# A change to a kernel

A Trainium2 kernel in raw Bass. Each change is traced through the code before it is run; then its result is given, and at the end why.

## The inputs

From the reference program:

~~~python
kernel_name = 'mk_audio_tower_d2_tok_audfeat768_r4_24239d'
~~~

The reference program's inputs, by name, type and shape:

~~~text
x: float32 [4, 64, 750]
L0_tok_w_t3: float32 [1, 4, 3]
L0_tok_b_t3: float32 [1]
L0_tok_w_c3: float32 [1, 4, 3]
L0_tok_b_c3: float32 [1]
L0_tok_w_t5: float32 [1, 4, 5]
L0_tok_b_t5: float32 [1]
L0_tok_w_c5: float32 [1, 4, 5]
L0_tok_b_c5: float32 [1]
L0_tok_w_t7: float32 [1, 4, 7]
L0_tok_b_t7: float32 [1]
L0_tok_w_c7: float32 [1, 4, 7]
L0_tok_b_c7: float32 [1]
L0_attn_Wq: float32 [192, 192]
L0_attn_Wk: float32 [192, 192]
L0_attn_Wv: float32 [192, 192]
L0_attn_Wo: float32 [192, 192]
L0_ffn_norm_w: float32 [192]
L0_ffn_router_w: float32 [8, 192]
L0_ffn_gate_w: float32 [8, 384, 192]
L0_ffn_up_w: float32 [8, 384, 192]
L0_ffn_down_w: float32 [8, 192, 384]
L1_attn_wq: float32 [192, 768]
L1_attn_wk: float32 [192, 768]
L1_attn_wv: float32 [192, 768]
L1_attn_wproj: float32 [768, 192]
L1_attn_bproj: float32 [192]
L1_attn_rk_v: float32 [30, 64]
L1_attn_rk_h: float32 [30, 64]
L1_attn_rv_v: float32 [30, 64]
L1_attn_rv_h: float32 [30, 64]
L1_ffn_Ws: float32 [192, 8]
L1_ffn_bs: float32 [8]
L1_ffn_W1: float32 [8, 192, 768]
L1_ffn_b1: float32 [8, 768]
L1_ffn_W2: float32 [8, 768, 192]
L1_ffn_b2: float32 [8, 192]
~~~

## The kernel

This version passes the check below. Parts that the changes do not touch are left out, as marked.

~~~python
import itertools
import numpy as np
import concourse.bass as bass
from concourse import mybir
from contextlib import ExitStack
F32 = mybir.dt.float32
F32R = mybir.dt.float32r
I32 = mybir.dt.int32
U32 = mybir.dt.uint32
ALU = mybir.AluOpType
ACT = mybir.ActivationFunctionType
AX = mybir.AxisListType
B, D, L = 4, 64, 750
KS = (3, 5, 7)
E = len(KS) * D
CH, P = 6, 125
NT = B * CH
H0, FEAT = 12, 16
EPS = 1e-5
HALF = L // 2
# ... lines 21 to 65 left out
class Chain:
    def __init__(self, eng, sem):
        self.eng, self.sem, self.n = eng, sem, 0
    def __call__(self, ins):
        self.n += 1
        ins.then_inc(self.sem, 1)
        self.eng.wait_ge(self.sem, self.n)
class Stage:
    def __init__(self, nc):
        self.nc, self.stack, self.all = nc, ExitStack(), []
    def enter_context(self, semaphore):
        self.all.append(self.stack.enter_context(semaphore))
        return self.all[-1]
# ... lines 79 to 85 left out
def token_mixer_and_attention(nc, keep, A, h, ident, W4):
    ctx = ExitStack()
    with ctx:
        def sb(name, shape, dt=F32):
            return ctx.enter_context(nc.sbuf_tensor(name, shape, dt))
        def sem(name):
            return keep.enter_context(nc.semaphore(name))
# ... lines 93 to 129 left out
        S = sb("S", [128, L])
# ... lines 131 to 149 left out
        ps = [ctx.enter_context(nc.psum_tensor(f"psA{i}", [128, 512], F32)) for i in range(8)]
        s_x, s_w, s_cst = sem("s_x"), sem("s_w"), sem("s_cst")
        s_id = sem("s_id")
        s_a, s_v, s_g = sem("s_a"), sem("s_v"), sem("s_g")
        s_xt, s_xtc = sem("s_xt"), sem("s_xtc")
# ... lines 155 to 165 left out
        s_y, s_yn, s_yt, s_ytc, s_o, s_h = (sem(n) for n in ("s_y", "s_yn", "s_yt", "s_ytc", "s_o", "s_h"))
        block = ctx.enter_context(nc.Block())
        @block.sync
        def _(sp):
            for b in range(B):
                sp.dma_start(xd[:, b, :], A["x"][b]).then_inc(s_x, 16)
            sp.dma_start(wt[:], A["wt"]).then_inc(s_w, 16)
            sp.dma_start(wc[:], A["wc"]).then_inc(s_w, 16)
            sp.dma_start(sel[:], A["sel"]).then_inc(s_w, 16)
            sp.dma_start(selxy[:], A["selxy"]).then_inc(s_w, 16)
            sp.dma_start(merge[:], A["merge"]).then_inc(s_w, 16)
            sp.dma_start(one9[:], A["one9"]).then_inc(s_w, 16)
            sp.dma_start(wo[:], A["Wo0T"].rearrange("(k f) e -> f k e", f=96)).then_inc(s_w, 16)
            sp.wait_ge(s_g, 2)
            for to, k in ((wqk[:, 0], "Wq0T"), (wqk[:, 1], "Wk0T"), (wv, "Wv0T")):
                sp.dma_start(to[:, 0, :], A[k][0:128, :]).then_inc(s_w, 16)
                sp.dma_start(to[0:D, 1, :], A[k][128:E, :]).then_inc(s_w, 16)
# ... lines 183 to 187 left out
            sp.wait_ge(s_w, 208)
# ... lines 189 to 193 left out
        def _(pool):
# ... lines 195 to 218 left out
            for j in range(3):
                pool.wait_ge(s_w4hi, j + 1)
                pool.tensor_tensor(w4[:, j, 1, :], raw[:, j, 0, :], w4[:, j, 0, :].bitcast(F32), ALU.subtract
                                   ).then_inc(s_w4lo, 1)
                pool.wait_ge(s_w4lo, 2 * j + 1)
                pool.tensor_tensor(w4[0:64, j, 3, :], raw[0:64, j, 1, :], w4[0:64, j, 2, :].bitcast(F32), ALU.subtract
# ... lines 225 to 227 left out
        def _(pe):
            pe.wait_ge(s_x, 16 * B)
            pe.wait_ge(s_id, 1)
            for c in range(CH):
                for b in range(B):
# ... lines 233 to 235 left out
                    if g % 8 == 7:
                        last.then_inc(s_xt, 1)
# ... lines 238 to 242 left out
            pe.wait_ge(s_w, 208)
# ... lines 244 to 311 left out
            for b in range(B):
# ... lines 313 to 315 left out
                for f in range(2):
                    for n in range(2):
                        last = nc.tensor.matmul(ps[2 * f + n][0:NF, 0:HALF], sel[:, b, f, :],
                                                (phiT if f == 0 else S)[:, n * HALF:(n + 1) * HALF],
# ... lines 320 to 324 left out
            for t in range(NT + 2):
                if t < NT:
# ... lines 327 to 329 left out
                    nc.tensor.matmul(ps[t % 2][0:P, 0:E + H0], Ft[:, b, c * P:(c + 1) * P], C[:, b, :],
                                     start=True, stop=True).then_inc(s_y, 1)
# ... lines 332 to 350 left out
        def _(act):
            link = Chain(act, s_a)
            for g in range(3):
                act.wait_ge(s_xt, g + 1)
# ... lines 355 to 401 left out
        def _(dve):
# ... lines 403 to 406 left out
            link(v.tensor_reduce(smean[:], xd[:], AX.X, ALU.add))
            v.tensor_scalar(nmean[:], smean[:], -1.0 / L, None, ALU.mult).then_inc(s_mean, 1)
            v.tensor_scalar(statC[:, 0:16:4], smean[:], 1.0 / L, None, ALU.mult)
            v.tensor_reduce(statC[:, 2:16:4], xd[:], AX.X, ALU.max)
            link(v.tensor_reduce(statC[:, 3:16:4], xd[:], AX.X, ALU.min))
            dve.wait_ge(s_xtc, 3)
            xg = xT[:].rearrange("p c b d -> p (c b) d")
            cg = xc[:].rearrange("p c b d -> p (c b) d")
            link(v.tensor_reduce(mtok[:], xg, AX.X, ALU.add))
            link(v.tensor_scalar(mtok[:], mtok[:], 1.0 / D, None, ALU.mult))
            link(v.tensor_tensor(cg, xg, mtok[:].unsqueeze(2).broadcast_to([P, NT, D]), ALU.subtract))
            link(v.tensor_tensor(cg, cg, cg, ALU.mult))
            v.tensor_reduce(m1[:].rearrange("p b c -> p (b c)"), cg, AX.X, ALU.add).then_inc(s_var, 1)
            v.tensor_copy(statT[:, :, 0:16:4], mtok[:].rearrange("p (c b) -> p c b", b=B))
            v.tensor_reduce(statT[:, :, 2:16:4], xT[:], AX.X, ALU.max)
            link(v.tensor_reduce(statT[:, :, 3:16:4], xT[:], AX.X, ALU.min))
# ... lines 423 to 430 left out
            link(v.tensor_tensor(rtc[:, 0, :], rtc[:, 0, :], bm[0:D, 0, :], ALU.subtract))
            v.tensor_tensor(rtc[:, 1, :], rtc[:, 0, :], rtc[:, 0, :], ALU.mult).then_inc(s_usq, 1)
            link(v.tensor_copy(basis[:, :, :, 0], rtc[:, 0, :].rearrange("d (b k) -> d k b", k=3)))
            for k in range(3):
                rows, slot = (slice(0, D), slice(D, 2 * D))[k % 2], k // 2
                for a in range(3):
                    v.tensor_copy(qku[rows, 0, slot, :, 3 * a:3 * a + 3],
                                  basis[:, k, :, a:a + 1].broadcast_to([D, B, 3]))
                    v.tensor_copy(qku[rows, 1, slot, :, 3 * a:3 * a + 3], basis[:, k])
                v.tensor_copy(vu[rows, slot].rearrange("d b i r -> d (b i) r"),
                              basis[:, k, :, :].rearrange("d b i -> d (b i)").unsqueeze(2).broadcast_to([D, 12, NR]))
# ... lines 442 to 448 left out
            link(v.tensor_reduce(m1[:], hm[:], AX.X, ALU.add))
# ... lines 450 to 453 left out
            link(v.tensor_tensor(ag, hg, mg.unsqueeze(2).broadcast_to([P, NT, 3]), ALU.subtract))
            link(v.tensor_tensor(aq[:], ak[:], ak[:], ALU.mult))
            link(v.tensor_reduce(rs[:], aq[:], AX.X, ALU.add))
            dve.wait_ge(s_v0, 1)
            link(v.tensor_reduce(v0[:], ps[3][:, 0:12].rearrange("p (b k) -> p b k", k=3), AX.X, ALU.add))
            link(v.tensor_tensor(rs[:], rs[:], v0[0:P, :].unsqueeze(2).broadcast_to([P, B, CH]), ALU.add))
# ... lines 460 to 467 left out
            def product(out, n, a, src):
                link(v.tensor_tensor(pg[:, :, out:out + n], pg[:, :, 1 + a:2 + a].broadcast_to([P, NT, n]),
# ... lines 470 to 480 left out
            link(v.tensor_reduce(Mx[:], qk[:].rearrange("p (h f) -> p h f", f=FEAT), AX.X, ALU.add))
# ... lines 482 to 484 left out
            link(v.tensor_tensor_scan(S[:], ones[:], phiT[:], 0.0, ALU.mult, ALU.add))
            link(v.tensor_copy(v0[:, 0:1], S[:, L - 1:L]))
            v.tensor_scalar(S[:], S[:], v0[:, 0:1], None, ALU.add).then_inc(s_S, 1)
# ... lines 488 to 491 left out
            for b in range(B):
# ... lines 493 to 495 left out
                for i in range(3):
                    last = v.tensor_tensor(T3[:, i, :].rearrange("r (h e) -> r h e", e=FEAT),
                                           T2[:, b, :].unsqueeze(2).broadcast_to([NR, H0, FEAT]),
# ... lines 499 to 506 left out
            def residual(t):
# ... lines 508 to 511 left out
                v.tensor_tensor(hk, hk, hm[:, b, c, :].unsqueeze(2).broadcast_to([P, 3, D]), ALU.add).then_inc(s_h, 1)
            for t in range(NT):
                dve.wait_ge(s_y, t + 1)
# ... lines 515 to 517 left out
                v.tensor_tensor(yn[:, t % 2, :].rearrange("p (h e) -> p h e", e=FEAT),
                                ps[t % 2][0:P, 0:E].rearrange("p (h e) -> p h e", e=FEAT),
                                rden[:, t % 2, :].unsqueeze(2).broadcast_to([P, H0, FEAT]), ALU.mult).then_inc(s_yn, 1)
                if t >= 2:
                    residual(t - 2)
            residual(NT - 2)
            residual(NT - 1)
            dve.wait_ge(s_h, NT)
NE, SLOT = 8, 128
# ... lines 527 to 532 stand in the diff
ROW_PARTS = (slice(0, 112), slice(112, P))
class Moe:
    def __init__(self, name, top, width, gated):
        self.name, self.top, self.width, self.gated = name, top, width, gated
        self.tiles = (NT * P * top - NE) // SLOT + NE
        self.turns = (self.tiles - 2) // RING
        self.rest = self.tiles - RING * self.turns
# ... lines 540 to 545 stand in the diff
    name, top, S, turns, rest = cfg.name, cfg.top, cfg.tiles, cfg.turns, cfg.rest
    ctx = ExitStack()
    with ctx:
        def sb(n, shape, dt=F32):
            return ctx.enter_context(nc.sbuf_tensor(f"{name}_{n}", shape, dt))
        def sem(n):
            return keep.enter_context(nc.semaphore(f"{name}_{n}"))
        w1 = sb("w1", [128, NE, 4, cfg.cols], F32R)
        w2 = sb("w2", [128, NE, cfg.kc, E])
        wr = sb("wr", [96, 2, NE])
        row = sb("row", [P, E if cfg.gated else NE])
        b2 = None if cfg.gated else sb("b2", [128, NE, E])
# ... lines 558 to 564 stand in the diff
            n = xn
        got = [xn, n]
        posi = sb("posi", [P, 2, top, NT], I32)
        at = sb("at", [P, top, NT], BF16)
        lane = sb("lane", [P, top, NT], BF16)
        num_p = sb("num_p", [P, 1])
        num_t = sb("num_t", [P, top, NT], BF16)
        iott = sb("iott", [P, S], BF16)
        iotl = sb("iotl", [P, SLOT], BF16)
        padrow = sb("padrow", [128, S])
        who = sb("who", [128, 3, S])
        take = sb("take", [128, RING * (turns + 2)], U32)
        give = sb("give", [128, S], U32)
        rows = sb("rows", [128, RING, 2], U32)
# ... lines 579 to 584 left out
        lm = sb("lm", [P, NT])
# ... lines 586 to 589 left out
        pe_ = sb("pe", [P, top, NT])
# ... lines 591 to 593 left out
        iots = sb("iots", [1, S + 2])
# ... lines 595 to 600 left out
        cnt = sb("cnt", [128, NE])
        big = sb("big", [128, NE, NT])
        nt_ = sb("nt", [128, NE])
        cum = sb("cum", [128, NE])
        pos = sb("pos", [P, NT, NE])
        posf = sb("posf", [P, top, NT])
        ecmp = sb("ecmp", [1, S + 2, NE])
# ... lines 608 to 625 stand in the diff
        nH = cfg.width // 384
        psH = ctx.enter_context(nc.psum_tensor(f"{name}_psH", [128, nH, 512], F32))
        psY = ctx.enter_context(nc.psum_tensor(f"{name}_psY", [128, 512], F32))
        s_w, s_r, s_z, s_X, s_cst = sem("w"), sem("r"), sem("z"), sem("X"), sem("cst")
        s_v, s_ln, s_sd, s_n, s_xn = sem("v"), sem("ln"), sem("sd"), sem("n"), sem("xn")
        s_rt, s_rc, s_lg, s_ls, s_ex, s_m, s_rank, s_pos = (sem(k) for k in (
            "rt", "rc", "lg", "ls", "ex", "m", "rank", "pos"))
        s_eid, s_num, s_b, s_who = sem("eid"), sem("num"), sem("b"), sem("who")
        s_col, s_turn = sem("col"), sem("turn")
        s_in = [sem(f"in{j}") for j in range(RING)]
        s_st = [sem(f"st{j}") for j in range(RING)]
        s_w1 = [sem(f"w1_{e}") for e in range(NE)]
        s_wb, s_wh, s_wl = sem("wb"), sem("wh"), sem("wl")
# ... lines 639 to 645 stand in the diff
            sp.dma_start(wr[:], A[f"{name}_wr"]).then_inc(s_r, 16)
            sp.dma_start(row[:], A[f"{name}_row"].partition_broadcast(P)).then_inc(s_r, 16)
            if not cfg.gated:
                sp.dma_start(bias_lo[:].bitcast(F32), A[f"{name}_b1"]).then_inc(s_wb, 16)
# ... lines 650 to 660 stand in the diff
                sp.dma_start(b2[:].rearrange("p x e -> p (x e)"), A[f"{name}_b2"].partition_broadcast(128)
                             ).then_inc(s_w, 16)
                sp.wait_ge(s_z, 3)
# ... lines 664 to 687 stand in the diff
            pool.memset(ones[:], 1.0)
            pool.memset(take[:, S:], 0)
            pool.memset(tri[:], 1.0)
            pool.iota(iotx[:], pattern=[[0, NT], [1, NE]], base=NE, channel_multiplier=0,
                      allow_small_or_imprecise_dtypes=True)
            pool.iota(iot128[:], pattern=[[SLOT, NT]], base=0, channel_multiplier=0,
                      allow_small_or_imprecise_dtypes=True)
            pool.iota(iott[:], pattern=[[1, S]], base=0, channel_multiplier=0,
                      allow_small_or_imprecise_dtypes=True)
            pool.iota(iotl[:], pattern=[[1, SLOT]], base=0, channel_multiplier=0,
                      allow_small_or_imprecise_dtypes=True)
            pool.iota(num_p[:], pattern=[[0, 1]], base=1, channel_multiplier=1, allow_small_or_imprecise_dtypes=True)
            pool.iota(num_t[:], pattern=[[NT, top], [1, NT]], base=0, channel_multiplier=0,
                      allow_small_or_imprecise_dtypes=True)
            pool.iota(padrow[:], pattern=[[SLOT, S]], base=top * NTOK + 1, channel_multiplier=1,
                      allow_small_or_imprecise_dtypes=True)
            pool.iota(iots[:], pattern=[[1, S + 2]], base=0, channel_multiplier=0,
# ... lines 705 to 709 left out
            if not cfg.gated:
# ... lines 711 to 713 left out
            for j in range(RING):
                row0 = top * NTOK + (S + j) * SLOT
                pool.dma_start(Y[row0:row0 + SLOT, :], zero[:]).then_inc(s_st[j], 16)
            pool.wait_ge(s_num, 1)
            pool.tensor_tensor(tile1[:, :, :, 1, :].rearrange("p k t s -> p (k t) s"),
                               tile0[:].rearrange("p k t s -> p (k t) s"),
                               num_t[:].rearrange("p k t -> p (k t)").unsqueeze(2).broadcast_to([P, top * NT, S]),
                               ALU.mult).then_inc(s_who, 1)
            def gather(j):
                pool.indirect_dma_start(out=xg[:, j, :], out_offset=None, in_=X,
# ... lines 724 to 733 stand in the diff
            for j in range(RING):
# ... lines 735 to 741 stand in the diff
                    pool.wait_ge(s_col, 2 * RING * i + (2 * j + 3))
                    pool.sem_inc(s_turn, 1)
                    gather(j)
                    pool.wait_ge(s_y, RING * i + (j + 2))
                    pool.sem_inc(s_turn, 1)
                    scatter(j)
            for j in range(rest):
                pool.wait_ge(s_st[j], 16 * (turns + 1))
            pool.tensor_copy(rows[:, 0:rest, 1], give[:, RING * turns:S]).then_inc(s_col, 1)
            pool.wait_ge(s_col, 2 * RING * turns + 2)
            for j in range(rest):
                pool.wait_ge(s_y, RING * turns + j + 2)
                scatter(j)
            for j in range(RING):
                pool.wait_ge(s_in[j], 16 * (turns + 1))
                pool.wait_ge(s_st[j], 16 * (turns + 1 + (j < rest)))
        @block.tensor
        def _(pe):
# ... lines 760 to 766 left out
            for t in range(NT):
                pe.wait_ge(s_xn if cfg.gated else s_n, t + 1)
                if t >= RING:
                    pe.wait_ge(s_rc, t - RING + 1)
                for k in range(2):
                    last = nc.tensor.transpose(psG[t % 2][0:96, t // 2 % 2, k * P:(k + 1) * P],
                                               xn[:, t, 96 * k:96 * k + 96], ident[0:P, 0:P])
# ... lines 774 to 784 left out
            for k in range(top):
                pe.wait_ge(s_b, k + 1)
                for t in range(NT):
                    last = nc.tensor.matmul(psY[:, 0:2 * S], lane1[:, k, t, :],
                                            tile1[:, k, t, :, :].rearrange("p n s -> p (n s)"),
                                            start=(k == 0 and t == 0), stop=(k == top - 1 and t == NT - 1))
            last.then_inc(s_rank, 1)
            def to_columns(buf):
                nc.tensor.transpose(psX[:, 0:SLOT], xg[:, buf, 0:128], ident[:])
                last = nc.tensor.transpose(psX[0:64, SLOT:2 * SLOT], xg[:, buf, 128:E], ident[:])
                last.then_inc(s_xt, 1)
            def first_products(buf, e):
                half = cfg.cols // 2
                for g in range(2):
                    for x, (m, k) in enumerate(FIRST):
                        tokens, rows_ = xT[:, buf, m, :], 128
                        if k == 3 and not cfg.gated:
                            tokens, rows_ = xB[0:BLO + 1, buf, :], BLO + 1
                        last = nc.tensor.matmul(psG[buf][:, g, 0:half], tokens,
                                                w1[0:rows_, bass.ds(e, 1), k, g * half:(g + 1) * half].rearrange(
# ... lines 805 to 810 stand in the diff
            pe.wait_ge(s_z, 3)
            for j in range(2):
                pe.wait_ge(s_in[j], 16)
                if j:
                    pe.wait_ge(s_xc, 1)
                to_columns(j)
            pe.wait_ge(s_xc, 2)
            pe.sem_inc(s_ht, 1)
            pe.sem_inc(s_c, 1)
# ... lines 820 to 825 stand in the diff
                        pe.wait_ge(s_in[(j + 2) % RING], 16 * i + 16 * (1 + (j + 2) // RING))
                        pe.wait_ge(s_xc, RING * i + (j + 2))
                        to_columns((j + 2) % RING)
                    pe.wait_ge(s_h, RING * i + (j + 2))
                    pe.wait_ge(s_hc, RING * i + (j + 1))
                    for k in range(cfg.kc):
# ... lines 832 to 835 left out
                    if j < ahead + 1:
                        nc.tensor.reg_load(owner[1 - j % 2], eid[0:1, bass.ds(RING * i + (j + 1), 1)])
# ... lines 838 to 840 left out
                    pe.wait_ge(s_y, RING * i + (j + 1))
                    for k in range(cfg.kc):
                        last = nc.tensor.matmul(psY[:, 0:E], hidT[:, k * 128:(k + 1) * 128],
                                                w2[:, bass.ds(here, 1), k, :].rearrange("f o e -> f (o e)"),
                                                start=(k == 0), stop=(k == cfg.kc - 1))
# ... lines 846 to 850 left out
        def _(act):
            act.wait_ge(s_ln, 1)
            nc.scalar.activation(rstd[:], rstd[:], ACT.Sqrt).then_inc(s_sd, 1)
            if cfg.gated:
# ... lines 855 to 861 left out
            if not cfg.gated:
# ... lines 863 to 874 left out
            def columns(buf):
                nc.scalar.activation(xT[:, buf, 0, :], psX[:, 0:SLOT], ACT.Copy)
                if not cfg.gated:
                    nc.scalar.activation(xB[0:64, buf, :], psX[0:64, SLOT:2 * SLOT], ACT.Copy)
                nc.scalar.activation(xT[0:64, buf, 2, :], psX[0:64, SLOT:2 * SLOT], ACT.Copy).then_inc(s_xh, 1)
            for j in range(2):
                act.wait_ge(s_xt, j + 1)
                columns(j)
            def turn(i, count, ahead):
                for j in range(count):
                    if cfg.gated:
# ... lines 886 to 893 left out
                    if j < ahead:
                        act.wait_ge(s_xt, RING * i + (j + 3))
# ... lines 896 to 900 left out
        def _(dve):
# ... lines 902 to 914 left out
            if cfg.gated:
# ... lines 916 to 918 left out
            if cfg.gated:
# ... lines 920 to 922 left out
            for t in range(NT + 1):
                if t < NT:
                    v.tensor_scalar(n[:, t, :], h[:, t, :], mv[:, t, 0:1], rstd[:, t:t + 1], ALU.subtract,
                                    ALU.mult).then_inc(s_n, 1)
                if cfg.gated and t:
                    dve.wait_ge(s_n, t)
                    v.scalar_tensor_tensor(xn[:, t - 1, :], n[:, t - 1, :], msq[:, t - 1:t], row[:], ALU.mult,
                                           ALU.mult).then_inc(s_xn, 1)
            def rest_of_weights(e):
                dve.wait_ge(s_wh, e + 1)
                v.tensor_tensor(w1[:, e, 1, :], w1[:, e, 1, :].bitcast(F32), w1[:, e, 0, :].bitcast(F32), ALU.subtract)
                v.tensor_tensor(w1[0:64, e, 3, :], w1[0:64, e, 3, :].bitcast(F32), w1[0:64, e, 2, :].bitcast(F32),
                                ALU.subtract).then_inc(s_wl, 1)
            soon = 5 if cfg.gated else NE
            for e in range(soon):
                rest_of_weights(e)
            if cfg.gated:
                link(v.tensor_tensor(h[:], h[:], n[:], ALU.add))
            else:
                dve.wait_ge(s_wb, 17)
                v.tensor_tensor(bias_lo[:], bias_lo[:].bitcast(F32), bias_hi[:].bitcast(F32), ALU.subtract).then_inc(s_wb, 1)
# ... lines 944 to 946 left out
            if cfg.gated:
                link(v.tensor_copy(lg[:], lps))
            else:
                link(v.tensor_tensor(lg[:], lps, row[:].unsqueeze(1).broadcast_to([P, NT, NE]), ALU.add))
            link(v.tensor_reduce(lm[:], lg[:], AX.X, ALU.max))
            v.tensor_tensor(lg[:], lg[:], lm[:].unsqueeze(2).broadcast_to([P, NT, NE]), ALU.subtract).then_inc(s_ls, 1)
            dve.wait_ge(s_ex, 1)
            link(v.tensor_reduce(lm[:], lg[:], AX.X, ALU.add))
            link(v.reciprocal(lm[:], lm[:]))
            link(v.tensor_tensor(pr[:], lg[:], lm[:].unsqueeze(2).broadcast_to([P, NT, NE]), ALU.mult))
            dve.wait_ge(s_z, 2)
            for k in range(top):
                link(v.tensor_reduce(pe_[:, k, :], pr[:], AX.X, ALU.max))
                link(v.tensor_tensor(tmp[:], pr[:], pe_[:, k, :].unsqueeze(2).broadcast_to([P, NT, NE]), ALU.is_equal))
                link(v.scalar_tensor_tensor(tmp[:].rearrange("p t e -> p (t e)"), tmp[:].rearrange("p t e -> p (t e)"),
                                            -float(NE), iotx[:].rearrange("p t e -> p (t e)"), ALU.mult, ALU.add))
                link(v.tensor_reduce(idx[:], tmp[:], AX.X, ALU.min))
                link(v.tensor_scalar(idx[:], idx[:], float(NE), None, ALU.add))
                link(v.tensor_tensor(oh[:, k, :, :], iotx[:], idx[:].unsqueeze(2).broadcast_to([P, NT, NE]),
                                     ALU.is_equal))
                if k + 1 < top:
# ... lines 968 to 970 left out
            if top == 2:
# ... lines 972 to 978 left out
            link(v.tensor_tensor(exc[:], inc[:], tot[:], ALU.subtract))
            link(v.tensor_tensor(cnt[:], inc[:, :, NT - 1], exc[:, :, 0], ALU.subtract))
            link(v.tensor_tensor(big[:], cnt[:].unsqueeze(2).broadcast_to([128, NE, NT]),
                                 iot128[:].unsqueeze(1).broadcast_to([128, NE, NT]), ALU.is_gt))
            link(v.tensor_reduce(nt_[:], big[:], AX.X, ALU.add))
            link(v.tensor_tensor_scan(cum[:], ones[:, 0:NE], nt_[:], 0.0, ALU.mult, ALU.add))
            link(v.tensor_tensor(ecmp[:], iots[:].unsqueeze(2).broadcast_to([1, S + 2, NE]),
                                 cum[0:1, :].unsqueeze(1).broadcast_to([1, S + 2, NE]), ALU.is_ge))
            link(v.tensor_reduce(eidf[:], ecmp[:], AX.X, ALU.add))
            link(v.tensor_scalar(eidf[:], eidf[:], float(NE - 1), None, ALU.min))
            v.tensor_copy(eid[:], eidf[:]).then_inc(s_eid, 1)
            link(v.tensor_tensor(cnt[:], cum[:], nt_[:], ALU.subtract))
            link(v.tensor_scalar(cnt[:], cnt[:], float(SLOT), None, ALU.mult))
            link(v.tensor_tensor(cnt[:], cnt[:], exc[:, :, 0], ALU.subtract))
            link(v.tensor_tensor(exc[:], exc[:], cnt[:].unsqueeze(2).broadcast_to([128, NE, NT]), ALU.add))
            link(v.tensor_tensor(pos[:], exc[0:P].rearrange("p e t -> p t e"),
                                 psG[0][0:P, 0, 0:NT * NE].rearrange("p (t e) -> p t e", e=NE), ALU.add))
            for k in range(top):
                link(v.tensor_tensor(tmp[:], pos[:], oh[:, k], ALU.mult))
                link(v.tensor_reduce(posf[:, k, :], tmp[:], AX.X, ALU.add))
            shape = [P, top * NT, S]
            link(v.tensor_copy(posi[:, 0], posf[:]))
            link(v.tensor_scalar(posi[:, 1], posi[:, 0], SLOT_BITS, None, ALU.logical_shift_right))
            link(v.tensor_scalar(posi[:, 0], posi[:, 0], SLOT - 1, None, ALU.bitwise_and))
            link(v.tensor_copy(at[:], posi[:, 1]))
            link(v.tensor_copy(lane[:], posi[:, 0]))
# ... lines 1005 to 1011 stand in the diff
                                ).then_inc(s_b, 1)
            dve.wait_ge(s_num, 1)
            v.tensor_scalar(tile1[:, :, :, 0, :].rearrange("p k t s -> p (k t) s"),
                            tile0[:].rearrange("p k t s -> p (k t) s"), num_p[:], None, ALU.mult).then_inc(s_who, 1)
            for e in range(soon, NE):
                rest_of_weights(e)
            dve.wait_ge(s_rank, 2)
            link(v.tensor_copy(who[:, 2, :], psY[:, 0:S]))
            link(v.scalar_tensor_tensor(who[:, 0, :], psY[:, S:2 * S], float(P), who[:, 2, :], ALU.mult, ALU.add))
            link(v.tensor_scalar(who[:, 1, :], who[:, 0, :], 0.0, None, ALU.is_equal))
            link(v.tensor_tensor(who[:, 2, :], who[:, 1, :], padrow[:], ALU.mult))
            link(v.tensor_tensor(who[:, 2, :], who[:, 2, :], who[:, 0, :], ALU.add))
            link(v.tensor_scalar(who[:, 2, :], who[:, 2, :], -1.0, None, ALU.add))
            link(v.tensor_copy(give[:], who[:, 2, :]))
            link(v.tensor_tensor(who[:, 0, :], who[:, 0, :], who[:, 1, :], ALU.add))
            if top == 2:
                link(v.tensor_scalar(who[:, 1, :], who[:, 0, :], float(NTOK), -float(NTOK), ALU.is_gt, ALU.mult))
# ... lines 1029 to 1034 stand in the diff
            def rest_of_tokens(i, j):
                dve.wait_ge(s_xh, RING * i + (j + 1))
                v.tensor_tensor(xT[:, j % 2, 1, :], psX[:, 0:SLOT], xT[:, j % 2, 0, :].bitcast(F32), ALU.subtract)
                v.tensor_tensor(xT[64:128, j % 2, 2, :], psX[0:64, SLOT:2 * SLOT],
                                xT[0:64, j % 2, 2, :].bitcast(F32), ALU.subtract).then_inc(s_xc, 1)
            def gated_hidden(i, j):
                dve.wait_ge(s_gu, 2 * RING * i + (2 * j + 2))
# ... lines 1042 to 1048 left out
            def turn(i, count, ahead):
                for j in range(count):
                    if j < ahead - (count < RING):
                        rest_of_tokens(i, j + 2)
                    if cfg.gated and j < ahead:
                        gated_hidden(i, j + 1)
                    dve.wait_ge(s_c, RING * i + (j + 2))
                    dve.wait_ge(s_st[j], 16 * i + 16)
                    if cfg.gated:
                        v.tensor_copy(y[:, j, :], psY[:, 0:E]).then_inc(s_y, 1)
                    else:
# ... lines 1060 to 1066 stand in the diff
            rest_of_tokens(0, 1)
            owner = None if cfg.gated else nc.vector.alloc_register(f"{name}_expert")
            if cfg.gated:
# ... lines 1070 to 1090 stand in the diff
    return {
        "m0_wr": t(f["L0_ffn_router_w"].T.reshape(2, 96, NE).transpose(1, 0, 2)),
        "m0_row": f["L0_ffn_norm_w"],
        "m0_w1": t(gu.transpose(2, 0, 1)),
        "m0_w2": t(f["L0_ffn_down_w"].transpose(2, 0, 1).reshape(3, 128, NE, E).transpose(1, 2, 0, 3)),
        "m1_wr": t(f["L1_ffn_Ws"].reshape(2, 96, NE).transpose(1, 0, 2)),
        "m1_row": f["L1_ffn_bs"],
# ... lines 1098 to 1102 left out
NH, HD, GRID, REACH = 12, 64, 27, 14
# ... lines 1104 to 1107 left out
HP = 14 * GRID
PART = (0, L - HP)
NPR = HG // 2
NVG = -(-(L - 1) // GRID)
SCALE = HD ** -0.5
RV, RH, ONE, DEN = 64, 96, 127, 95
# ... lines 1114 to 1132 left out
def relative_inputs(f):
    def rows(table, n, g):
        at = np.zeros(n, int) if g is None else np.clip(np.arange(n) - g, -REACH, REACH) + REACH + 1
        return table[at]
    out = {}
    for key, v, hh in (("rq", f["L1_attn_rk_v"], f["L1_attn_rk_h"]), ("rv", f["L1_attn_rv_v"], f["L1_attn_rv_h"])):
        for side, table, n, count in (("v", v, NVG, NVG), ("h", hh, GRID, GRID)):
            t = np.zeros((128, count + 1, 64), table.dtype)
            for g in range(count + 1):
                r = np.concatenate([rows(table, n, None if g == 0 else g - 1), table[0:1]])
# ... lines 1143 to 1145 left out
                else:
                    at = RV if side == "v" else RH
                    t[at:at + n + 1, g] = r
                    if side == "v":
                        t[0:64, g] = np.eye(64, dtype=table.dtype)
# ... lines 1151 to 1170 left out
def window_attention(nc, keep, A, h, ident, W4):
    ctx = ExitStack()
    with ctx:
        def sb(n, shape, dt=F32):
            return ctx.enter_context(nc.sbuf_tensor(f"a1_{n}", shape, dt))
        def sem(n):
            return keep.enter_context(nc.semaphore(f"a1_{n}"))
# ... lines 1178 to 1203 left out
        psS = [ctx.enter_context(nc.psum_tensor(f"a1_S{i}", [128, 2, 512], F32)) for i in range(2)]
        psM = ctx.enter_context(nc.psum_tensor("a1_M", [128, 2, 512], F32))
        psO = ctx.enter_context(nc.psum_tensor("a1_O", [128, 2, 512], F32))
# ... lines 1207 to 1209 left out
        s_w, s_oh, s_oz, s_og = sem("w"), sem("oh"), sem("oz"), sem("og")
# ... lines 1211 to 1251 left out
        dens = nc.dram_tensor("a1_dens", (HG, L), F32, kind="Internal").ap()
        rdens = nc.dram_tensor("a1_rdens", (HG, L + 1), F32, kind="Internal").ap()
# ... lines 1254 to 1261 left out
        block = ctx.enter_context(nc.Block())
        @block.sync
        def _(sp):
            def load(to, j, half, done):
                sp.dma_start(to[:].bitcast(F32), W4[j][:, :, half * HG * HD:(half + 1) * HG * HD]).then_inc(done, 16)
# ... lines 1267 to 1276 left out
            for t, k in ((rqv, "rqv"), (rqh, "rqh"), (rv, "rv")):
                sp.dma_start(t[:], A["a1_" + k]).then_inc(s_w, 16)
# ... lines 1279 to 1327 left out
        def _(pool):
# ... lines 1329 to 1334 left out
            with pool.Fori(0, B) as i:
                wait = waiter(pool, i)
                for half in range(2):
                    for u in range(half * HG, half * HG + HG):
# ... lines 1339 to 1341 left out
                        pool.tensor_tensor(qlo[0:ONE, u % HG % QLO, :], work[0:ONE, u % HG, 0:L],
                                           qhi[0:ONE, u % HG, :].bitcast(F32), ALU.subtract
# ... lines 1344 to 1357 left out
        def relative_rows(eng, wait, half, par, copy, done):
            for m, (side, runs) in enumerate(TABLE_SETS):
                wait("table_product", half * NTS + m + 1)
                rows, at = (NVG + 1, RV) if side == "v" else (GRID + 1, RH)
                dst = work[at:at + rows, par::2, :]
                for z, (gs, n) in enumerate(runs):
                    src = t_banks[m % 4][64 * z + 32 * par:64 * z + 32 * par + rows, 0:len(gs) * NPR * n]
# ... lines 1365 to 1375 left out
        def _(pe):
# ... lines 1377 to 1465 left out
            def query_tables(i, half):
# ... lines 1467 to 1475 left out
                for m, (side, runs) in enumerate(TABLE_SETS):
                    bank_free(m)
                    table = rqv if side == "v" else rqh
                    for a in range(max(len(gs) for gs, n in runs)):
                        for z, (gs, n) in enumerate(runs):
                            if a < len(gs):
                                last = nc.tensor.matmul(
                                    t_banks[m % 4][64 * z:64 * z + 64, a * NPR * n:(a + 1) * NPR * n],
                                    table[:, gs[a] + 1, :], query_tokens(side, gs[a], n), start=True, stop=True)
# ... lines 1485 to 1499 left out
            def boundary(old, new):
                def token_values(c):
                    if new is None:
# ... lines 1503 to 1516 left out
                def project_out(c):
                    if old is None:
# ... lines 1519 to 1530 left out
                def first_rows(x):
                    if new is None:
# ... lines 1533 to 1538 left out
                    if x == 0 and old is not None:
# ... lines 1540 to 1658 left out
            pe.wait_ge(s_w, 16 * 3)
# ... lines 1660 to 1667 left out
        def _(act):
# ... lines 1669 to 1722 left out
            def boundary(old, new):
# ... lines 1724 to 1734 left out
                if old is not None:
# ... lines 1736 to 1743 left out
            def words(i, half, last_batch):
                wait = waiter(act, i)
                u0 = half * HG
                def output(u):
# ... lines 1748 to 1753 left out
                    rows = (L - 1 - HP) // GRID
                    end = rest + rows * GRID
# ... lines 1756 to 1761 left out
                def turn_sums(u, part):
                    by_column = turning[RH:128, :].rearrange("p (b a) -> p b a", a=NVG)
                    by_row = work[RH:128, u % HG, 0:GRID * GRID].rearrange("p (a b) -> p b a", b=GRID)
                    if part == 0:
# ... lines 1766 to 1774 left out
                for x in range(HG * CH):
# ... lines 1776 to 1782 left out
                    for to in (Phi, PT):
                        last = nc.scalar.activation(to[:, wd % 2, :].rearrange("p (a l) -> p a l", a=2),
# ... lines 1785 to 1823 left out
        def _(dve):
# ... lines 1825 to 1839 left out
            def normalise(i, c):
                t = i * CH + c
                v.tensor_scalar(nb[:, c, :], h[:, bass.ds(t, 1), :].rearrange("p o e -> p (o e)"),
                                mean[:, bass.ds(t, 1)], rstd[:, bass.ds(t, 1)], ALU.subtract,
                                ALU.mult).then_inc(sg["tokens_normal"], 1)
            def split_tokens(i, g):
                waiter(dve, i)("columns_rounded", g + 1)
                at = slice(2 * g * P, 2 * (g + 1) * P)
                if g == 0:
                    v.tensor_tensor(hn[:, 1, L:L + 1], psM[:, 0, 0:1], hn[:, 0, L:L + 1].bitcast(F32), ALU.subtract)
                    v.tensor_tensor(hn[64:128, 2, L:L + 1], psM[0:64, 0, 2 * P:2 * P + 1],
                                    hn[0:64, 2, L:L + 1].bitcast(F32), ALU.subtract)
                v.tensor_tensor(hn[:, 1, at], psM[:, g % 2, 0:2 * P], hn[:, 0, at].bitcast(F32), ALU.subtract)
                v.tensor_tensor(hn[64:128, 2, at], psM[0:64, g % 2, 2 * P:4 * P], hn[0:64, 2, at].bitcast(F32),
                                ALU.subtract).then_inc(sg["columns_ready"], 1)
            def add_bias(i):
                waiter(dve, i)("tokens_normal", CH)
                hb = h[:, bass.ds(i * CH, CH), :]
                v.tensor_tensor(hb, hb, bp[:].unsqueeze(1).broadcast_to([P, CH, E]), ALU.add).then_inc(s_bp, 1)
            def keys_part(i, half, n):
                waiter(dve, i)("khi_ready", half * 6 + n + 1)
                pr, a = n // 2, n % 2
                for par in range(2):
                    to = slice(a * HALF, (a + 1) * HALF)
                    last = v.tensor_tensor(klo[0:64, 2 * pr + par, to], psM[64 * par:64 * par + 64, a, a:a + HALF],
                                           khi[0:64, 2 * pr + par, to].bitcast(F32), ALU.subtract)
# ... lines 1866 to 1906 left out
            def boundary(old, new):
                def values_rest(c):
                    if new is None:
# ... lines 1910 to 1912 left out
                    v.tensor_tensor(vlo[:, c, :, :],
                                    psS[1][0:P, c % 2, 0:HG * HD].rearrange("p (h d) -> p h d", d=HD),
                                    vhi[:, c, :, 0:64].bitcast(F32), ALU.subtract).then_inc(sg["vlo_ready"], 1)
                def first_maxima(x):
                    if new is None:
# ... lines 1918 to 1920 left out
                def first_row():
                    if new is None:
                        return
                    to_row(new[0], new[1] * HG)
                def update(c):
                    if old is None:
# ... lines 1927 to 1934 left out
                    hc = h[:, bass.ds(i * CH + c, 1), :].rearrange("p o e -> p (o e)")
                    v.tensor_tensor(hc, hc, psO[0:P, c % 2, 0:E], ALU.add).then_inc(sg["h_updated"], 1)
                if new is not None:
# ... lines 1938 to 1962 left out
                if old is not None:
                    waiter(dve, old[0])("h_updated", (old[1] + 1) * CH)
            def words(i, half, last_batch):
# ... lines 1966 to 1979 left out
                for x in range(HG * CH):
# ... lines 1981 to 1990 left out
                    v.tensor_tensor(Plo[:, wd % 2, :], PT[:, wd % 2, :], Phi[:, wd % 2, :].bitcast(F32),
                                    ALU.subtract).then_inc(sg["exp_rest"], 1)
# ... lines 1993 to 2051 left out
def build(nc, A, out):
    ctx = ExitStack()
    with ctx:
        h = ctx.enter_context(nc.sbuf_tensor("h", [P, NT, E], F32))
        ident = ctx.enter_context(nc.sbuf_tensor("ident", [128, 128], F32))
        W4 = [nc.dram_tensor(f"a1_w4{k}", (128, 4, NH * HD), F32, kind="Internal").ap() for k in "qkv"]
# ... lines 2058 to 2064 left out
def kernel(**inputs):
# ... lines 2066 to 2069 left out
    for name, a in host_inputs(inputs).items():
        a = np.ascontiguousarray(a)
        arrays[f"in_{name}"] = a
        A[name] = nc.dram_tensor(f"in_{name}", a.shape, mybir.dt.from_np(a.dtype), kind="ExternalInput").ap()
    out = nc.dram_tensor("out_0", (B, L, E), F32, kind="ExternalOutput").ap()
# ... lines 2075 to 2077 left out
~~~

## The check

Each version is built for the chip and then run in the instruction-level simulator with its race detector on. The run must end, and the outputs must be finite and agree with the reference within bounds. A version can fail by a data race, a semaphore race, a deadlock, NaN or inf, wrong values, a read of memory that it has not written, or a refusal by the build. The simulator fills memory that was never written with NaN and refuses most reads of bytes that still belong to an earlier tile. The race detector takes semaphore waits and drains, with what follows from them, as order. Queue order serves between TensorE's matmuls and transposes, except in the row-tile case below; on another engine it does not order a compute instruction's write after an earlier compute instruction's read, whatever the distance. It also counts as data races, when nothing orders them, two engines on one PSUM bank and 32-partition quadrant, reads included; two matmuls from different row tiles of one tiling mode into one bank and quadrant; and two Pool instructions in which different Q7 cores both read or both write the same 16 partitions, the cores being counted from each operand's start partition. A wait on an engine's compute instruction covers its earlier compute instructions. Most reads of SBUF or PSUM bytes last written under another tensor's name are refused, padding included.

## Change 1, to the kernel above

~~~diff
--- before.py
+++ after.py
@@ -527,6 +527,7 @@
 SLOT_BITS = SLOT.bit_length() - 1
 BF16 = mybir.dt.bfloat16
 RING = 4
+PARTS = 3
 FIRST = ((0, 0), (0, 1), (1, 0), (2, 2), (2, 3))
 BHI, BLO = 64, 96
 NTOK = NT * P
@@ -540,6 +541,7 @@
         assert 2 <= self.rest
         self.cols = 2 * width if gated else width
         self.kc = width // 128
+        self.wide = E if gated else 2 * E
 MOE0 = Moe("m0", 2, 384, True)
 MOE1 = Moe("m1", 1, 768, False)
 def moe(nc, keep, A, h, ident, cfg, out):
@@ -558,7 +560,7 @@
         n = sb("n", [P, NT, E]) if cfg.gated else None
         with ExitStack() as late:
             lane1 = late.enter_context(nc.sbuf_tensor(f"{name}_lane1", [P, top, NT, SLOT], BF16))
-            xg = late.enter_context(nc.sbuf_tensor(f"{name}_xg", [SLOT, RING, E], F32))
+            xg = late.enter_context(nc.sbuf_tensor(f"{name}_xg", [SLOT, RING, cfg.wide], F32))
             y = late.enter_context(nc.sbuf_tensor(f"{name}_y", [SLOT, RING, E], F32))
         xn = sb("xn", [P, NT, E])
         if not cfg.gated:
@@ -608,18 +610,24 @@
         eidf = sb("eidf", [1, S + 2])
         eid = sb("eid", [1, S + 2], I32)
         xB = None if cfg.gated else sb("xB", [128, 2, SLOT], F32R)
+        part = None if cfg.gated else sb("part", [P, PARTS, NT], BF16)
+        prob = None if cfg.gated else sb("prob", [128, S])
+        tile0 = None if cfg.gated else sb("tile0", [P, top, NT, S], BF16)
         with ExitStack() as early:
             def table(n, shape, dt):
                 return early.enter_context(nc.sbuf_tensor(f"{name}_{n}", shape, dt))
-            tile0 = table("tile0", [P, top, NT, S], BF16)
+            tile0 = table("tile0", [P, top, NT, S], BF16) if cfg.gated else tile0
             tile1 = table("tile1", [P, top, NT, 2, S], BF16)
             bias_hi = None if cfg.gated else table("bias_hi", [NE, cfg.cols], F32R)
             bias_lo = None if cfg.gated else table("bias_lo", [NE, cfg.cols], F32R)
         xT = sb("xT", [128, 2, 3, SLOT], F32R)
         act_g = sb("act_g", [SLOT, cfg.width]) if cfg.gated else None
         hid = sb("hid", [SLOT, cfg.width])
+        with ExitStack() as early:
+            tileP = None if cfg.gated else early.enter_context(
+                nc.sbuf_tensor(f"{name}_tileP", [P, NT, PARTS, S], BF16))
         hidT = sb("hidT", [128, cfg.width])
-        X = nc.dram_tensor(f"{name}_X", (NTOK, E), F32, kind="Internal").ap()
+        X = nc.dram_tensor(f"{name}_X", (NTOK, cfg.wide), F32, kind="Internal").ap()
         Y = nc.dram_tensor(f"{name}_Y", (top * NTOK + (S + RING) * SLOT, E), F32, kind="Internal").ap()
         psX = ctx.enter_context(nc.psum_tensor(f"{name}_psX", [128, 512], F32))
         psG = [ctx.enter_context(nc.psum_tensor(f"{name}_psG{i}", [128, 2, 512], F32)) for i in range(2)]
@@ -639,7 +647,9 @@
         s_xh = sem("xh")
         s_xt, s_xc, s_gu, s_sg, s_h, s_ht, s_hc, s_c, s_y = (sem(k) for k in (
             "xt", "xc", "gu", "sg", "h", "ht", "hc", "c", "y"))
-        s_got, s_out, s_res = [sem(f"got{b}") for b in range(B)], sem("out"), sem("res")
+        s_got, s_res = [sem(f"got{b}") for b in range(B)], sem("res")
+        s_part, s_prob, s_b2 = sem("part"), sem("prob"), sem("b2")
+        stored = 16 * len(ROW_PARTS) * B * (1 if cfg.gated else 2)
         block = ctx.enter_context(nc.Block())
         @block.sync
         def _(sp):
@@ -650,11 +660,16 @@
             for e in range(NE):
                 sp.dma_start(w1[:, e, 1, :].bitcast(F32), A[f"{name}_w1"][0:128, e]).then_inc(s_w1[e], 16)
                 sp.dma_start(w1[0:64, e, 3, :].bitcast(F32), A[f"{name}_w1"][128:E, e]).then_inc(s_w1[e], 16)
+            def store(tokens, b, to):
+                for ps in ROW_PARTS:
+                    sp.dma_start(X[b * L:(b + 1) * L, to:to + E].rearrange("(c p) e -> p c e", p=P)[ps],
+                                 tokens[ps, b * CH:(b + 1) * CH, :]).then_inc(s_X, 16)
+            if not cfg.gated:
+                for b in range(B):
+                    store(h, b, E)
             for b in range(B):
                 sp.wait_ge(s_xn if cfg.gated else s_n, CH * (b + 1))
-                for ps in ROW_PARTS:
-                    sp.dma_start(X[b * L:(b + 1) * L, :].rearrange("(c p) e -> p c e", p=P)[ps],
-                                 xn[ps, b * CH:(b + 1) * CH, :]).then_inc(s_X, 16)
+                store(xn, b, 0)
             for e in range(NE):
                 sp.dma_start(w2[:, e], A[f"{name}_w2"][:, e]).then_inc(s_w, 16)
             if not cfg.gated:
@@ -664,24 +679,18 @@
                 sp.wait_ge(s_wb, 18)
                 for row_, part in ((BHI, bias_hi), (BLO, bias_lo)):
                     sp.dma_start(w1[row_:row_ + 1, :, 3, :].bitcast(F32), part[:].bitcast(F32)).then_inc(s_w, 16)
-            sp.wait_ge(s_X, 16 * len(ROW_PARTS) * B)
+            sp.wait_ge(s_X, stored)
             for j in range(RING):
                 sp.wait_ge(s_st[j], 16 * (turns + 1 + (j < rest)))
-            for b in range(B):
-                for k in range(top):
-                    for ps in ROW_PARTS:
-                        sp.dma_start(got[k][ps, b * CH:(b + 1) * CH, :],
-                                     Y[k * NTOK + b * L:k * NTOK + (b + 1) * L, :].rearrange(
-                                         "(c p) e -> p c e", p=P)[ps]).then_inc(s_got[b], 16)
-            for b in range(B):
-                sp.wait_ge(s_got[b], 16 * len(ROW_PARTS) * top)
-            if out is not None:
+            if cfg.gated:
                 for b in range(B):
-                    sp.wait_ge(s_res, CH * (b + 1))
-                    for ps in ROW_PARTS:
-                        sp.dma_start(out[b].rearrange("(c p) e -> p c e", p=P)[ps],
-                                     h[ps, b * CH:(b + 1) * CH, :]).then_inc(s_out, 16)
-                sp.wait_ge(s_out, 16 * len(ROW_PARTS) * B)
+                    for k in range(top):
+                        for ps in ROW_PARTS:
+                            sp.dma_start(got[k][ps, b * CH:(b + 1) * CH, :],
+                                         Y[k * NTOK + b * L:k * NTOK + (b + 1) * L, :].rearrange(
+                                             "(c p) e -> p c e", p=P)[ps]).then_inc(s_got[b], 16)
+                for b in range(B):
+                    sp.wait_ge(s_got[b], 16 * len(ROW_PARTS) * top)
         @block.gpsimd
         def _(pool):
             pool.memset(zero[:], 0.0).then_inc(s_z, 1)
@@ -724,10 +733,16 @@
                                         in_offset=bass.IndirectOffsetOnAxis(ap=rows[:, j, 0:1], axis=0)
                                         ).then_inc(s_in[j], 16)
             def scatter(j):
-                pool.indirect_dma_start(
-                    out=Y, out_offset=bass.IndirectOffsetOnAxis(ap=rows[:, j, 1:2], axis=0),
-                    in_=y[:, j, :], in_offset=None).then_inc(s_st[j], 16)
-            pool.wait_ge(s_X, 16 * len(ROW_PARTS) * B)
+                if out is None:
+                    pool.indirect_dma_start(
+                        out=Y, out_offset=bass.IndirectOffsetOnAxis(ap=rows[:, j, 1:2], axis=0),
+                        in_=y[:, j, :], in_offset=None).then_inc(s_st[j], 16)
+                else:
+                    pool.indirect_dma_start(
+                        out=out.rearrange("b l e -> (b l) e"),
+                        out_offset=bass.IndirectOffsetOnAxis(ap=rows[:, j, 1:2], axis=0),
+                        in_=y[:, j, :], in_offset=None, bounds_check=NTOK - 1, oob_is_err=False).then_inc(s_st[j], 16)
+            pool.wait_ge(s_X, stored)
             pool.wait_ge(s_pos, 1)
             pool.tensor_copy(rows[:, :, 0], take[:, 0:RING]).then_inc(s_col, 1)
             pool.wait_ge(s_col, 1)
@@ -735,7 +750,10 @@
                 gather(j)
             with pool.Fori(0, turns) as i:
                 for j in range(RING):
-                    pool.wait_ge(s_xt, RING * i + (j + 1))
+                    if cfg.gated:
+                        pool.wait_ge(s_xt, RING * i + (j + 1))
+                    else:
+                        pool.wait_ge(s_y, RING * i + (j + 2))
                     pool.wait_ge(s_st[j], 16 * i + 16)
                     pool.tensor_copy(rows[:, j, 0:1], take[:, bass.ds(RING * i + (RING + j), 1)]).then_inc(s_col, 1)
                     pool.tensor_copy(rows[:, j, 1:2], give[:, bass.ds(RING * i + j, 1)]).then_inc(s_col, 1)
@@ -805,6 +823,13 @@
                                                     "d o f -> d (o f)"),
                                                 start=(x == 0), stop=(x == len(FIRST) - 1))
                     last.then_inc(s_gu, 1)
+            def probabilities():
+                pe.wait_ge(s_part, 1)
+                for t in range(NT):
+                    last = nc.tensor.matmul(psY[:, 256:256 + PARTS * S], lane1[:, 0, t, :],
+                                            tileP[:, t, :, :].rearrange("p n s -> p (n s)"),
+                                            start=(t == 0), stop=(t == NT - 1))
+                last.then_inc(s_prob, 1)
             pe.wait_ge(s_eid, 1)
             pe.wait_ge(s_w, 16 * (NE + (0 if cfg.gated else 3)))
             pe.wait_ge(s_wl, NE)
@@ -820,6 +845,8 @@
             owner = [nc.tensor.alloc_register(f"{name}_owner{j}") for j in range(2)]
             nc.tensor.reg_load(owner[0], eid[0:1, 0:1])
             first_products(0, nc.tensor.snap(owner[0], min_val=0, max_val=NE - 1))
+            if not cfg.gated:
+                probabilities()
             def turn(i, count, ahead):
                 for j in range(count):
                     if j < ahead:
@@ -1005,7 +1032,7 @@
             v.tensor_tensor(tile0[:].rearrange("p k t s -> p (k t) s"),
                             at[:].rearrange("p k t -> p (k t)").unsqueeze(2).broadcast_to(shape),
                             iott[:].unsqueeze(1).broadcast_to(shape), ALU.is_equal).then_inc(s_num, 1)
-            dve.wait_ge(s_X, 16 * len(ROW_PARTS) * B)
+            dve.wait_ge(s_X, stored)
             for k in range(top):
                 v.tensor_tensor(lane1[:, k], iotl[:].unsqueeze(1).broadcast_to([P, NT, SLOT]),
                                 lane[:, k, :].unsqueeze(2).broadcast_to([P, NT, SLOT]), ALU.is_equal
@@ -1029,6 +1056,15 @@
                 link(v.tensor_tensor(who[:, 0, :], who[:, 0, :], who[:, 1, :], ALU.add))
             link(v.tensor_scalar(who[:, 0, :], who[:, 0, :], -1.0, None, ALU.add))
             v.tensor_copy(take[:, 0:S], who[:, 0, :]).then_inc(s_pos, 1)
+            if not cfg.gated:
+                for x in range(PARTS):
+                    link(v.tensor_copy(part[:, x, :], pe_[:, 0, :] if x == 0 else lm[:]))
+                    if x + 1 < PARTS:
+                        link(v.tensor_tensor(lm[:], pe_[:, 0, :] if x == 0 else lm[:], part[:, x, :], ALU.subtract))
+                dve.wait_ge(s_w, 16 * (NE + 3))
+                v.tensor_tensor(tileP[:], tile0[:, 0].unsqueeze(2).broadcast_to([P, NT, PARTS, S]),
+                                part[:].rearrange("p x t -> p t x").unsqueeze(3).broadcast_to([P, NT, PARTS, S]),
+                                ALU.mult).then_inc(s_part, 1)
             v.sem_inc(s_h, 1)
             v.sem_inc(s_hc, 1)
             v.sem_inc(s_y, 1)
@@ -1060,7 +1096,10 @@
                         nc.vector.reg_load(owner, eid[0:1, bass.ds(RING * i + j, 1)])
                         here = nc.vector.snap(owner, min_val=0, max_val=NE - 1)
                         v.tensor_tensor(y[:, j, :], psY[:, 0:E], b2[:, bass.ds(here, 1), :].rearrange(
-                            "p o e -> p (o e)"), ALU.add).then_inc(s_y, 1)
+                            "p o e -> p (o e)"), ALU.add).then_inc(s_b2, 1)
+                        dve.wait_ge(s_b2, RING * i + (j + 1))
+                        v.scalar_tensor_tensor(y[:, j, :], y[:, j, :], prob[:, bass.ds(RING * i + j, 1)],
+                                               xg[:, j, E:2 * E], ALU.mult, ALU.add).then_inc(s_y, 1)
                     if j < ahead:
                         hidden_columns(i, j + 1)
             rest_of_tokens(0, 0)
@@ -1070,21 +1109,25 @@
                 gated_hidden(0, 0)
             else:
                 dve.wait_ge(s_eid, 1)
-                dve.wait_ge(s_w, 16 * (NE + 3))
+                dve.wait_ge(s_prob, 1)
+                link(v.tensor_copy(prob[:], psY[:, 256:256 + S]))
+                for x in range(1, PARTS):
+                    link(v.tensor_tensor(prob[:], prob[:], psY[:, 256 + x * S:256 + (x + 1) * S], ALU.add))
             hidden_columns(0, 0)
             with dve.Fori(0, turns) as i:
                 turn(i, RING, RING)
             turn(turns, rest, rest - 1)
-            for t in range(NT):
-                if t % CH == 0:
-                    dve.wait_ge(s_got[t // CH], 16 * len(ROW_PARTS) * top)
-                for k in range(top):
-                    ins = v.scalar_tensor_tensor(h[:, t, :], got[k][:, t, :], pe_[:, k, t:t + 1], h[:, t, :], ALU.mult,
-                                                 ALU.add)
-                    if k + 1 < top:
-                        link(ins)
-                ins.then_inc(s_res, 1)
-            dve.wait_ge(s_res, NT)
+            if cfg.gated:
+                for t in range(NT):
+                    if t % CH == 0:
+                        dve.wait_ge(s_got[t // CH], 16 * len(ROW_PARTS) * top)
+                    for k in range(top):
+                        ins = v.scalar_tensor_tensor(h[:, t, :], got[k][:, t, :], pe_[:, k, t:t + 1], h[:, t, :], ALU.mult,
+                                                     ALU.add)
+                        if k + 1 < top:
+                            link(ins)
+                    ins.then_inc(s_res, 1)
+                dve.wait_ge(s_res, NT)
 def moe_inputs(f):
     t = np.ascontiguousarray
     gu = np.concatenate([f["L0_ffn_gate_w"], f["L0_ffn_up_w"]], axis=1)
~~~

### Trace

1. The hunks, in order.
 - Constants: `PARTS = 3`; `wide` is 192 gated, 384 ungated.
 - SBUF: `xg` becomes [128,4,wide]. New for MOE1: `part`, `prob`, a lasting `tile0`, and `tileP` on the bytes that `hidT` takes next. X becomes `wide` columns.
 - Semaphores: `s_out` goes; `s_part`, `s_prob`, `s_b2` come; `stored` is 128 gated, 256 ungated.
 - SP: `store` puts h in X columns 192:384 and xn in 0:192; the got loads stay gated only; the out stores go.
 - Pool: `scatter` goes to `out` with a bounds check; the gather reuse wait becomes `s_y` when ungated.
 - PE: `probabilities` into `psY[:, 256:349]`.
 - DVE: wait `stored`; part loop; `tileP`; two-step y; prob sum; residual gated only.

2. Sizes. MOE1: tiles = 2992//128 + 8 = 31, turns = 29//4 = 7, rest = 3. MOE0: 54, 13, 2, with `wide` = E, so X, `xg`, waits and tail keep their old meaning there.

3. Does the wider `xg` outgrow the bytes lent by xn? For MOE1, `lane1` is 24·128·2 = 6144 B, `xg` 4·384·4 = 6144, `y` 3072: 15360 against xn's 24·192·4 = 18432. It fits. The first gather follows `pool.wait_ge(s_X, stored)` and `s_pos`; `lane1` writes follow `dve.wait_ge(s_X, stored)`.

4. Semaphore `s_X`: ungated, 4 batches × 2 parts × 2 tensors = 16 DMAs × 16 = 256 = `stored`. Gated 8 × 16 = 128. Every printed wait asks the full total, so no mix of partial increments from DMAs in flight can meet it early.

5. Early store of h: is h final, and left alone? In the ungated branch the only printed h writer, `v.tensor_tensor(h[:], h[:], n[:], ALU.add)`, is gated, and the final residual is now gated as well. The preceding stage ends with DVE waiting on "h_updated" for its last writes. The stage handover itself is in left-out lines; it also has to cover every SBUF byte the stages reuse.

6. SBUF layout. The early group was tile0 1488 + tile1 2976 + two biases of 3072 = 10608 B. It is now 9120, while xT 3072 + hid 3072 + tileP (24·3·31·2 = 4464) is again 10608. Growth is tile0 1488, part 144, prob 124, about 1.7 KiB. The full total cannot be formed; the large printed tensors (w1 98304, w2 36864, h and xn 18432 each, b2 6144) reach about 174 KiB, and the small ones seen add a little over 20 KiB with this group, against 208 KiB.

7. What does `tileP` lie on? Offsets 6144..10608 cover most of `bias_lo` (6048..9120). The last reader of `bias_lo` is the SP DMA into w1. Total `s_w` is 8 w2 + 1 b2 + 2 bias = 11, so 176, and DVE does `dve.wait_ge(s_w, 16 * (NE + 3))` just before writing. SP had waited `s_wb` 18 before that DMA, so the earlier subtract and rounding are covered. Does this earlier wait block DVE? SP needs `s_z` 3, from early setup, and `s_wb` 18, which DVE gave before. No cycle. `b2`, whose old wait stood later, is covered too.

8. `hidT` then takes tileP's bytes. DVE's first `hidden_columns(0, 0)` comes after `dve.wait_ge(s_prob, 1)`, posted by the last tileP matmul.

9. Part loop. part0 = bf16(pe), lm = pe − part0, part1 = bf16(lm), lm −= part1, part2. Every step is linked, so each scalar stage sees completed data, and three 8-bit pieces carry fp32's 24 bits. `tile0` is 0/1, so products are exact. Shapes: in0 has steps (31, 0, 1), in1 (1, 24, 0) over [24,3,31]: three free dimensions. The Trainium skill gives this instruction three 3-D patterns, with partitions carried apart in the channel count; it fits.

10. psY. `probabilities` writes columns 256..349 of one bank, K = 125, M = 128. Prior DVE reads of psY (who) precede the instruction that posts `s_part`, so no collision. On the first start the bank's bits clear, but the rank group has ended. Then the first second-layer product writes psY 0:192: it waits `s_y` ≥ 1, which the early `v.sem_inc(s_y, 1)` meets. Could it collide with DVE's prob reads? The product reads `hidT`, which DVE writes in `hidden_columns(0, 0)` after the linked prob sums. PE's wait for hidT falls in lines 838 to 840, left out; the product without it would read unwritten data, and nothing in the change touches it. That wait puts the prob reads first.

11. Deadlock at start. PE: to_columns 0 and 1 need `s_xc` 1 and 2; DVE runs `rest_of_tokens(0, 0)` and `(0, 1)` before waiting `s_prob`. PE then does first_products(0) and probabilities, whose `s_part` came earlier on DVE. Both proceed.

12. y in two steps. Tile t = 4i+j: the add posts `s_b2` to t+1, DVE waits t+1, then (y·prob)+xg[E:2E] posts `s_y` t+2. At t=0: 1, 2; t=13: 14, 15; t=30: 31, 32. Same-engine read-after-write is closed by that wait. The gathered xg is visible through `s_in` → PE → `s_c`.

13. Reuse of `xg`. Before gather of t+4 Pool waits `s_y` ≥ t+2, exactly y(t) complete, which also follows PE's transpose of t; the old gather's read of `rows` is finished by the same chain. Does the later gather starve PE? At tile t PE needs tile t+2, gathered at Pool step t−2 after y(t−2). At t=2 it needs tile 4, gathered after y(0): already done. No cycle. The last gathers reach index 31, and `take` holds 36, zeroed past 31.

14. Scatter to out. Real rows are t·125+p, 0..2999, matching b·750+c·125+p. Empty slots give 3000 or more, beyond `NTOK - 1`, and are dropped under `oob_is_err=False`. The Trainium skill does not say how a dropped row is handled; the completion count has to arrive as usual. Each token goes to one slot, so rows are unique. Slot reuse still waits `s_st[j]` 16i+16, seeded by the zero DMA to Y. The end waits are 16·9 for j<3 and 16·8 for j=3, on Pool and SP.

15. Removed SP waits: `s_got`, `s_res`, `s_out` go together with their increments for MOE1; nothing printed still waits on them there. The output's completion is covered by `s_st`.

16. Numbers: prob for slot (lane, tile) is the token's pe; result h + pe·(psY+b2), as the removed residual formed it.

17. Weighing: no fault is found. The riskiest new accesses are tileP on `bias_lo`, closed by the `s_w` 176 wait, and the xg residual read, closed by Pool's `s_y` wait. Some doubt remains over the bounds-checked scatter and the unprinted space sum. Forecast: it should pass.

Verdict before the run: it passes the check (chance of passing: 80 in 100).

### Result

The version passed the check. It also gave the right result on a Trainium2 chip.

## Why change 1 passed

A near version failed with a data race:

~~~text
RaceCondition: Single-core race (core 0)
WRITE(m1_xT) without proper synchronization with prior op READ(m1_tile0) which is DVE instruction #2092, but this WRITE is only synchronized with DVE instructions through #2086.
Prior Instruction I-13076 : DVE TensorTensor wait:S[m1_w]>=176 out=[dt.bfloat16@m1_tileP_set:[[2232, 125], [1, 2232]]] in=[dt.bfloat16@m1_tile0_set:[[744, 125], [31, 24], [0, 3], [1, 31]], dt.bfloat16@m1_part_set:[[72, 125], [1, 24], [24, 3], [0, 31]]] op=AluOpType.mult  update:S[m1_part]++1
[cut]
~~~

From that version to this one:

~~~diff
--- before.py
+++ after.py
@@ -613,8 +613,9 @@
         part = None if cfg.gated else sb("part", [P, PARTS, NT], BF16)
         prob = None if cfg.gated else sb("prob", [128, S])
+        tile0 = None if cfg.gated else sb("tile0", [P, top, NT, S], BF16)
         with ExitStack() as early:
             def table(n, shape, dt):
                 return early.enter_context(nc.sbuf_tensor(f"{name}_{n}", shape, dt))
-            tile0 = table("tile0", [P, top, NT, S], BF16)
+            tile0 = table("tile0", [P, top, NT, S], BF16) if cfg.gated else tile0
             tile1 = table("tile1", [P, top, NT, 2, S], BF16)
             bias_hi = None if cfg.gated else table("bias_hi", [NE, cfg.cols], F32R)
~~~

The change adds a late reader of `tile0`: DVE's `tileP` multiply. The early group's bytes go next to `xT`, `hid` and `tileP`. For MOE1, `tile0` is 24·31·2 = 1488 B. In the near version it stood first in that group, so bytes 0..1488 lay under `xT` (0..3072).

The columns that fill `xT` start from `take`: `s_pos`, gather, `s_in`, PE's `s_xt`, then the activation copy. That chain orders the write only after DVE's `take` copy. Five linked part instructions and then the multiply follow it. The message fits: ordered through #2086, read at #2092, and 2086 + 5 + 1 = 2092. The writer is not named; it is likely the first copy into `xT`.

The line `tile0 = None if cfg.gated else sb("tile0", [P, top, NT, S], BF16)` gives `tile0` bytes of its own. Now `xT` covers `tile1` (2976 B) and 96 B of `bias_hi`. DVE waits for PE's reads of `tile1` with `dve.wait_ge(s_rank, 2)` before it makes `take`, and PE waits for `s_w` 176 before `to_columns`, so both are finished with.

The deciding rule, that a compute instruction's write needs waits or drains that order it after an earlier read of the same bytes, comes from the check and the message.

The trace in hindsight. No step decides it: the trace notes "a lasting tile0" and counts its 1488 B, but never asks what `xT` would overwrite. Steps 7 and 8 do close the sharing of `tileP` with `bias_lo` and `hidT`.

Step 11 is false in "to_columns 0 and 1 need `s_xc` 1 and 2": the first needs no `s_xc`, the second `s_xc` 1; `s_xc` 2 is awaited after both. Its no-cycle finding stands.

The other counts hold when redone, save step 6's "a little over 20 KiB", which is only an estimate: the small tensors whose shapes are printed come to about 18 KiB with the group. Step 10 rests on left-out lines for PE's wait on `hidT`, step 5 for the handover.

The pass settles the space sum and the dropped scatter rows in the simulator; the chip run gave right results too. The near version on a chip: not run.

To carry over. When a change adds a later read of a buffer whose bytes are lent on, list each tensor laid over it and check that the first write there waits for the new read, not just the old ones.
